# A change to a kernel

A Trainium2 kernel in raw Bass. Each change is traced through the code before it is run; then its result is given, and at the end why.

## The inputs

From the reference program:

~~~python
kernel_name = 'mk_flamingo_gated_d1_seqx_r2_e57c05'
~~~

The reference program's inputs, by name, type and shape:

~~~text
x: float32 [8, 100, 512]
ctx_1024: float32 [8, 722, 512]
mask_BxS2_bk0: bool [8, 722]
g_xattn: float32 [1]
g_ffn: float32 [1]
L0_xattn_Wq: float32 [512, 32]
L0_xattn_bq: float32 [32]
L0_xattn_Wk: float32 [512, 32]
L0_xattn_bk: float32 [32]
L0_xattn_Wv: float32 [512, 32]
L0_xattn_bv: float32 [32]
L0_xattn_Wout: float32 [512, 512]
L0_xattn_bout: float32 [512]
L0_ffn_router_w: float32 [8, 512]
L0_ffn_w13: float32 [8, 512, 2048]
L0_ffn_w2: float32 [8, 1024, 512]
~~~

## The kernel

This version passes the check below. Parts that the changes do not touch are left out, as marked.

~~~python
from contextlib import ExitStack
import concourse.bass as bass
from concourse import mybir
ALU = mybir.AluOpType
ACT = mybir.ActivationFunctionType
F32 = mybir.dt.float32
F32R = mybir.dt.float32r
I32 = mybir.dt.int32
U32 = mybir.dt.uint32
U8 = mybir.dt.uint8
AX = mybir.AxisListType
P = 128
# ... lines 13 to 16 left out
def gated_block(nc, x, xT, ctx_in, mask, smalls, Wout, bout, w13, w2, out):
    NB, SQ, H = x.shape
    SK = ctx_in.shape[3]
    D = 32
    E, NQ, _, UW = w13.shape
    HC = H // P
    QW = UW // HC // 2
    I = NQ * QW
    IC = I // P
# ... lines 26 to 28 left out
    VW = 2 * D
    CAP = -(-T // P) * P
    ROWS = E * CAP + P
    TILES = 2 * T // P + E + 1
    QC = QW // P
    W_UNITS = 2 * NQ + 2
    NO_TOKEN = 1 << 12
    QR = D + E
    O_K, O_V, O_BQ, O_KVB, O_G = HC * QR, HC * QR + HC * D, HC * QR + 2 * HC * D, HC * QR + 2 * HC * D + D, HC * QR + 2 * HC * D + D + 1
    NSM = smalls.shape[1]
    assert NQ * 2 * QW * 4 <= 8192 and 4 * D == P and NSM == O_G + 2
    mask = mask.bitcast(U8).rearrange("(p n) -> p n", p=P)
    es = ExitStack()
    with es:
        def sem(name):
            return es.enter_context(nc.semaphore(name))
        def sb(stack, name, shape, dt=F32):
            return stack.enter_context(nc.sbuf_tensor(name, shape, dt))
        xn2_d = nc.dram_tensor("xn2_d", [T, H], F32).ap()
        lists_d = nc.dram_tensor("lists_d", [ROWS, 2], I32).ap()
        out_rows = out.rearrange("b s d -> (b s) d")
        turnA = es.enter_context(nc.psum_tensor("turnA", [P, 1024], F32))
        turnB = es.enter_context(nc.psum_tensor("turnB", [P, 1024], F32))
        kvp = es.enter_context(nc.psum_tensor("kvp", [P, 1024], F32))
        scp = es.enter_context(nc.psum_tensor("scp", [P, 1024], F32))
        outp = turnA[:, 0:512]
        vP = turnA[:, 0:KT * D]
        qr = turnA[0:SQ, 512:512 + VW + E]
# ... lines 57 to 59 left out
        qTp = kvp[0:VW, 800:800 + SQ]
        rank = turnB[0:SQ, 900:900 + E]
        ident = sb(es, "ident", [P, P])
        ones = sb(es, "ones", [P, P])
        stage13 = sb(es, "stage13", [P, NQ, HC, 2 * QW])
        stage2 = sb(es, "stage2", [P, IC, H])
        w13h = sb(es, "w13h", [P, NQ, HC, 2 * QW], F32R)
        w13l = sb(es, "w13l", [P, NQ, HC, 2 * QW], F32R)
# ... lines 68 to 73 stand in the diff
        x_t = [sb(a, f"x_t{i}", [SQ, H]) for i in range(NX)]
        xT_t = [sb(a, f"xT_t{i}", [P, HC, SQ]) for i in range(NT)]
        mask_u = sb(a, "mask_u", [P, NB * KT], U8)
        mask_f = sb(a, "mask_f", [P, NB * KT])
        emask = sb(a, "emask", [P, NB, KT])
# ... lines 79 to 81 left out
        vn = [sb(a, f"vn{i}", [P, KT, VW]) for i in range(2)]
        qn = sb(a, "qn", [SQ, VW])
        qT = [sb(a, f"qT{i}", [VW, SQ]) for i in range(2)]
        la = [sb(a, f"la{i}", [SQ, E]) for i in range(3)]
        lg = [sb(a, f"lg{i}", [SQ, E]) for i in range(2)]
        headT = sb(a, "headT", [P, SQ])
        x2 = [sb(a, f"x2{i}", [SQ, H]) for i in range(2)]
# ... lines 89 to 95 stand in the diff
        inv_h = sb(a, "inv_h", [P, P])
        sel = sb(a, "sel", [P, D])
        g_t = sb(a, "g_t", [P, 2])
        tri = sb(a, "tri", [SQ, SQ])
        before8 = sb(a, "before8", [E, E + 1])
        tok = sb(a, "tok", [SQ, NB], I32)
        e_int = sb(a, "e_int", [SQ, E], I32)
        e_num = sb(a, "e_num", [SQ, E])
        e_off = sb(a, "e_off", [E, 1], I32)
        e_offf = sb(a, "e_offf", [E, 1])
        t_int = sb(a, "t_int", [E, TILES], I32)
        t_num = sb(a, "t_num", [E, TILES])
        empty = sb(a, "empty", [P, ROWS // P, 2], I32)
# ... lines 109 to 112 left out
        qx = sb(a, "qx", [SQ, VW])
# ... lines 114 to 127 left out
        both = sb(a, "both", [SQ, E])
        taken = sb(a, "taken", [SQ, NB + 1, E])
# ... lines 130 to 132 left out
        place = sb(a, "place", [SQ, NB, 2], I32)
        entry = sb(a, "entry", [SQ, NB, 2, 2], I32)
        cnt_i = sb(a, "cnt_i", [E, 2], I32)
        nt = sb(a, "nt", [E, 3])
        past = sb(a, "past", [E, TILES])
        ncum = sb(a, "ncum", [E, 1])
# ... lines 139 to 145 stand in the diff
        h_t = sb(es, "h_t", [P, NQ, QW])
# ... lines 147 to 160 stand in the diff
        ln2_stat ln2_aggr rstd2 nmean2 nlmax_done xn2_ready lexp_done
        lmax_done pidx_done idx_cast hot_made both_made taken_made rank_done hr_done place_made
        wgt_sum wgt_eps wgt_rec weight_made
        pool_w pool_held
        cnt_done cnt_int cnt_shift nt_f nt_ready cum_done ncum_copied past_made tilerow_done tiles_ready first_ready
        attn_done""".split()
        S = {n: sem(n) for n in names}
        names2 = """st13_0 st13_1 st13_2 st13_3 st2_0 st2_1
        w_hi w_lo gu_done silu_done h_done ht_done hh_done hl_done y_done y_ready
        list_in gidx_made gathered yw_free ent_kept ent_copied y_added xg_turned xh_done xl_done""".split()
        S.update({n: sem(n) for n in names2})
        block = es.enter_context(nc.Block())
        ROUNDS = range(-1, NB + 3)
        def live(b):
            return 0 <= b < NB
        def ring(name, n, b):
            return S[f"{name}{b % n}"], 16 * (b // n + 1)
        def unit_of(weights, unit):
            gate_up, down = weights
            if unit < 2 * NQ:
                q, r = unit // 2, unit % 2
                rows = slice(r * HC // 2, (r + 1) * HC // 2)
                return gate_up[:, q, rows, :]
            u = unit - 2 * NQ
# ... lines 185 to 194 left out
        def _(sp):
            def load_x(b):
                sp.dma_start(x_t[b % NX][:], x[b]).then_inc(S[f"x_in{b % NX}"], 16)
            def load_xT(b):
                sp.dma_start(xT_t[b % NT][:], xT[b]).then_inc(S[f"xT_in{b % NT}"], 16)
            def load_ctx(b):
                sp.dma_start(ctx_t[b % NC][:], ctx_in[b]).then_inc(S[f"ctx_in{b % NC}"], 16)
            sp.dma_start(sm[:], smalls).then_inc(S["small_in"], 16)
            load_x(0)
            load_xT(0)
            load_ctx(0)
# ... lines 206 to 216 stand in the diff
            sp.wait_ge(S["empty_made"], 1)
            sp.dma_start(lists_d.rearrange("(p r) t -> p r t", p=P), empty[:]).then_inc(S["lists_set"], 16)
            for b in range(3, NB):
                if b >= NX:
                    sp.wait_ge(S["x2_ready"], b - NX + 1)
                load_x(b)
                sp.wait_ge(S["q_done"], b - NT + 1)
                load_xT(b)
                sp.wait_ge(S["proj_done"], b - NC + 1)
                load_ctx(b)
            sp.wait_ge(S["wsum_done"], 1)
            for q in range(NQ):
                sp.dma_start(stage13[:, q, :, :], w13[0, q].rearrange("p (c n) -> p c n", c=HC)).then_inc(S[f"st13_{q}"], 16)
            for u in range(2):
                sp.dma_start(stage2[:, u * IC // 2:(u + 1) * IC // 2, :], w2[0, u].rearrange("p (c n) -> p c n", n=H)
                             ).then_inc(S[f"st2_{u}"], 16)
            sp.wait_ge(S["attn_done"], 4)
            sp.wait_ge(S["gathered"], 16)
            with sp.Fori(1, E) as e:
                for q in range(NQ):
                    sp.wait_ge(S["w_lo"], e * W_UNITS - W_UNITS + 2 * q + 2)
                    sp.dma_start(stage13[:, q, :, :], w13[bass.ds(e, 1), q].rearrange("o p (c n) -> p (o c) n", c=HC)
                                 ).then_inc(S[f"st13_{q}"], 16)
                for u in range(2):
                    sp.wait_ge(S["w_lo"], e * W_UNITS - 1 + u)
                    sp.dma_start(stage2[:, u * IC // 2:(u + 1) * IC // 2, :],
                                 w2[bass.ds(e, 1), u].rearrange("o p (c n) -> p (o c) n", n=H)
                                 ).then_inc(S[f"st2_{u}"], 16)
        @block.tensor
        def _(pe):
            def query(b):
                pe.wait_ge(*ring("xT_in", NT, b))
                if b >= 3:
                    pe.wait_ge(S["lg_made"], b - 2)
                for c in range(HC):
                    mm = pe.matmul(qr, xT_t[b % NT][:, c, :], wqr[:, c, :], start=(c == 0), stop=(c == HC - 1))
                mm.then_inc(S["q_done"], 1)
            def turn_query(b):
                pe.wait_ge(S["q_fixed"], 2 * (b + 1))
                pe.transpose(qTp, qn[:], ident[0:SQ, 0:SQ]).then_inc(S["q_turned"], 1)
            def project(b):
                pe.wait_ge(*ring("ctx_in", NC, b))
                pe.wait_ge(S["qT_copied"], b + 1)
                for step in range(HC // 2):
                    for k0, k1 in ((0, 512), (512, SK)):
                        for strip in range(4):
                            c = step + HC // 2 * (strip % 2)
                            o = (O_K if strip < 2 else O_V) + c * D
                            mm = pe.matmul(kvp[strip * D:(strip + 1) * D, k0:k1], sm[:, o:o + D],
                                           ctx_t[b % NC][:, c, k0:k1], start=(step == 0), stop=(step == HC // 2 - 1))
                mm.then_inc(S["proj_done"], 1)
            def turn_prob(b):
# ... lines 269 to 271 left out
                for k in range(KT):
                    o = k // 3 * 512 + k % 3 * SQ
                    mm = pe.transpose(turnB[:, o:o + SQ], prob[b % 2][:, k * P:(k + 1) * P], ident[0:SQ, 0:SQ])
# ... lines 275 to 280 stand in the diff
                    mm = pe.matmul(vP[:, k * D:(k + 1) * D], kv[b % 2][VW:2 * VW, k * P:(k + 1) * P], sel[VW:2 * VW, :],
                                   start=True, stop=True)
                mm.then_inc(S["v_turned"], 1)
            def scores(b):
                for k0, k1 in ((0, 512), (512, SK)):
                    mm = pe.matmul(scp[0:SQ, k0:k1], qT[b % 2][:], kv[b % 2][0:VW, k0:k1], start=True, stop=True)
                mm.then_inc(S["scores_done"], 1)
            def heads(b):
                pe.wait_ge(S["probT_copied"], b + 1)
# ... lines 290 to 295 stand in the diff
                        mm = pe.matmul(hd[strip * VW:(strip + 1) * VW, :], vn[b % 2][:, k, :], probT[:, k, :],
                                       start=(step == 0), stop=(step == KT // 2 - 1))
                mm.then_inc(S["head_done"], 1)
# ... lines 299 to 301 left out
                pe.matmul(rank, tri[:], both[:], start=True, stop=False)
                pe.matmul(rank, ones[0:SQ, 0:SQ], taken[:, b, :], start=False, stop=True).then_inc(S["rank_done"], 1)
            def outputs(b):
                pe.wait_ge(S["head_copied"], b + 1)
                pe.matmul(l9, headT[:], wx9[:], start=True, stop=True).then_inc(S["low_done"], 1)
# ... lines 307 to 328 stand in the diff
                mm = pe.matmul(small8, inv_h[:], sm[:, c * QR:(c + 1) * QR], start=(c == 0), stop=(c == HC - 1))
            mm.then_inc(S["wmean_done"], 1)
# ... lines 331 to 341 stand in the diff
                    query(i + 1)
# ... lines 343 to 354 stand in the diff
                    outputs(i - 1)
            pe.wait_ge(S["taken_made"], NB + 1)
            pe.wait_ge(S["kv_copied"], NB)
            pe.matmul(kvp[0:E, 800:801], taken[:, NB, :], ones[0:SQ, 0:1], start=True, stop=True).then_inc(S["cnt_done"], 1)
# ... lines 359 to 364 left out
            pe.wait_ge(S["hr_done"], 2 * NB)
            pe.wait_ge(S["x2_ready"], NB)
            pe.drain().then_inc(S["attn_done"], 1)
            def turn_x(t):
                pe.wait_ge(S["gathered"], 16 * t + 16)
                for c in range(HC):
                    mm = pe.transpose(scp[:, c * P:(c + 1) * P], xg[:, c * P:(c + 1) * P], ident[:])
                mm.then_inc(S["xg_turned"], 1)
            def gate_up(t, q, e):
                if q == 0:
                    pe.wait_ge(S["xl_done"], t + 1)
                pe.wait_ge(S["h_done"], NQ * t + q + 1)
                region = (turnA, turnB)[q // 2][:, (q % 2) * 512:(q % 2) * 512 + 2 * QW]
                terms = ((xTh, w13h), (xTl, w13h), (xTh, w13l))
                for c in range(HC):
                    if c % (HC // 2) == 0:
                        pe.wait_ge(S["w_lo"], e * W_UNITS + 2 * q + c // (HC // 2) + 1)
                    for i, (xp, wp) in enumerate(terms):
                        mm = pe.matmul(region, xp[:, c, :], wp[:, q, c, :], start=(c == 0 and i == 0), stop=(c == HC - 1 and i == 2))
                mm.then_inc(S["gu_done"], 1)
            def turn_h(t, q):
                pe.wait_ge(S["h_done"], NQ * t + NQ + q + 1)
                pe.wait_ge(S["hl_done"], NQ * t + q + 3)
                for j in range(QC):
                    mm = pe.transpose(kvp[:, (q % 2) * 512 + j * P:(q % 2) * 512 + (j + 1) * P],
                                      h_t[:, q, j * P:(j + 1) * P], ident[:])
                mm.then_inc(S["ht_done"], 1)
            def down(t, q, e):
                if q == 0:
                    pe.wait_ge(S["y_ready"], t + 1)
                if q % 2 == 0:
                    pe.wait_ge(S["w_lo"], e * W_UNITS + 2 * NQ + 1 + q // 2)
                pe.wait_ge(S["hl_done"], NQ * t + NQ + q + 1)
                terms = ((hTh, w2h), (hTl, w2h), (hTh, w2l))
                for j in range(QC):
                    for i, (hp, wp) in enumerate(terms):
                        mm = pe.matmul(scp[:, 512:512 + H], hp[:, q, j * P:(j + 1) * P], wp[:, q * QC + j, :],
                                       start=(q == 0 and j == 0 and i == 0), stop=(q == NQ - 1 and j == QC - 1 and i == 2))
                if q == NQ - 1:
                    mm.then_inc(S["y_done"], 1)
# ... lines 405 to 425 left out
        def _(act):
            act.wait_ge(S["small_in"], 16)
            act.activation(g_t[:], sm[:, O_G:O_G + 2], ACT.Tanh).then_inc(S["tanh_done"], 1)
            act.wait_ge(S["mask_made"], 1)
            act.activation(emask[:].rearrange("p b k -> p (b k)"), mask_f[:], ACT.Exp).then_inc(S["emask_made"], 1)
            def softmax_exp(b):
# ... lines 432 to 435 left out
                act.activation(prob[b % 2][:, 0:SK], scp[0:SQ, 0:SK], ACT.Exp, bias=sig[:, 2:3], scale=sig[:, 1:2]
# ... lines 437 to 443 left out
            def copy_probT(b):
# ... lines 445 to 447 left out
                act.activation(probT[:].rearrange("p (a k) s -> p a (k s)", a=2),
                               turnB[:].rearrange("p (a n) -> p a n", a=2)[:, :, 0:KT // 2 * SQ], ACT.Copy
                               ).then_inc(S["probT_copied"], 1)
            def normalise2(b):
                act.wait_ge(S["nmean2"], b + 1)
                if b >= 2:
                    act.wait_ge(S[f"xn2_put{b % 2}"], 16 * (b // 2))
                act.activation(xn2[b % 2][:], x2[b % 2][:], ACT.Identity, bias=rs2[:, 1:2], scale=rs2[:, 0:1]
                               ).then_inc(S["xn2_ready"], 1)
                act.wait_ge(S["xn2_ready"], b + 1)
                act.dma_start(xn2_d[b * SQ:(b + 1) * SQ, :], xn2[b % 2][:]).then_inc(S[f"xn2_put{b % 2}"], 16)
            def logit_exp(b):
# ... lines 460 to 462 left out
                act.activation(e8[:], ltop[:], ACT.Exp, bias=rs2[:, 2:3], scale=rs2[:, 0:1], accum_out=e8s[:]
                               ).then_inc(S["lexp_done"], 1)
            def copy_head(b):
                act.wait_ge(S["head_done"], b + 1)
                if b >= 1:
                    act.wait_ge(S["out_done"], b)
                act.activation(headT[:], hd, ACT.Copy).then_inc(S["head_copied"], 1)
# ... lines 470 to 482 stand in the diff
                if unit >= 2 * NQ:
                    act.wait_ge(S[f"st2_{unit - 2 * NQ}"], e * 16 + 16)
                if last is not None:
                    if unit < 2 * NQ:
                        act.wait_ge(S["gu_done"], NQ * last + NQ + unit // 2 + 1)
                    else:
                        act.wait_ge(S["y_done"], last + 2)
                dst, src = unit_of((w13h, w2h), unit), unit_of((stage13, stage2), unit)
                act.activation(dst, src, ACT.Copy).then_inc(S["w_hi"], 1)
# ... lines 492 to 516 stand in the diff
                act.activation(xTh[:], scp[:, 0:H].rearrange("p (c s) -> p c s", c=HC), ACT.Copy).then_inc(S["xh_done"], 1)
            def silu(t, q):
                act.wait_ge(S["gu_done"], NQ * t + NQ + q + 1)
                act.wait_ge(S["h_done"], NQ * t + q + 3)
                region = (turnA, turnB)[q // 2][:, (q % 2) * 512:(q % 2) * 512 + QW]
                act.activation(sg[q % 2][:], region, ACT.Silu).then_inc(S["silu_done"], 1)
            def h_hi(t, q):
                act.wait_ge(S["ht_done"], NQ * t + NQ + q + 1)
                act.wait_ge(S["y_done"], t + 1)
                act.activation(hTh[:, q, :], kvp[:, (q % 2) * 512:(q % 2) * 512 + QW], ACT.Copy).then_inc(S["hh_done"], 1)
            act.wait_ge(S["attn_done"], 4)
            act.wait_ge(S["tiles_ready"], 1)
            act.activation(sg[0][:, 0:1], ident[:, 0:1], ACT.Silu)
            def y_out(t):
# ... lines 531 to 533 left out
                act.activation(yw[:], scp[:, 512:512 + H], ACT.Copy, scale=ent[:, 1:2].bitcast(F32)
                               ).then_inc(S["y_ready"], 1)
            def tile(t, e_next):
                def split(*units):
                    if e_next is not None:
                        for unit in units:
                            split_hi(e_next, unit, t)
# ... lines 541 to 556 left out
            for unit in (8, 9):
                split_hi(0, unit, None)
# ... lines 559 to 564 left out
            t0, t1 = tiles_of(act, E - 1)
            with act.Fori(t0, t1) as t:
                tile(t, None)
        @block.vector
# ... lines 569 to 575 stand in the diff
                dve.memset(wx9[VW * r + D:VW * r + D + 1, E:E + 1], 1.0).then_inc(S["pick_made"], 1)
            dve.wait_ge(S["ident_made"], 1)
            dve.tensor_reduce(sel[:], ident[:].rearrange("p (j m) -> p m j", m=D), AX.X, ALU.add).then_inc(S["sel_made"], 1)
            def ln1_stats(b):
# ... lines 580 to 585 left out
            def fix_query(b):
# ... lines 587 to 590 left out
                dve.scalar_tensor_tensor(out=qn[:].rearrange("p (r d) -> p r d", r=2), in0=qr[:, 0:VW].rearrange("p (r d) -> p r d", r=2),
                                         scalar=rs1[b % 2][:, 0:1],
                                         in1=sm[0:SQ, O_BQ:O_BQ + D].unsqueeze(1).to_broadcast([SQ, 2, D]),
                                         op0=ALU.mult, op1=ALU.add).then_inc(S["q_fixed"], 1)
                dve.tensor_copy(la[b % 3][:], qr[:, VW:VW + E]).then_inc(S["q_fixed"], 1)
            def make_values(b):
# ... lines 597 to 603 stand in the diff
                                  emask[:, b, :].unsqueeze(2).to_broadcast([P, KT, D]), ALU.mult).then_inc(S["v_made"], 1)
            def score_stats(b):
                dve.wait_ge(S["scores_done"], b + 1)
# ... lines 607 to 613 left out
            def finish_sigma(b):
                dve.wait_ge(S["sig_root"], b + 1)
                if b >= 1:
                    dve.wait_ge(S["exp_done"], b)
                dve.tensor_scalar(sig[:, 3:4], sig[:, 0:1], (SK / (SK - 1)) ** 0.5, SIGMA_EPS, ALU.mult, ALU.add).then_inc(S["sig_sum"], 1)
                dve.wait_ge(S["sig_sum"], b + 1)
                dve.reciprocal(sig[:, 1:2], sig[:, 3:4]).then_inc(S["sig_rec"], 1)
                dve.wait_ge(S["sig_rec"], b + 1)
                dve.tensor_scalar(sig[:, 2:3], lns[:, 0:1], sig[:, 1:2], -1.0, ALU.mult, ALU.mult).then_inc(S["sig_ready"], 1)
            def raw_logits(b):
                dve.wait_ge(S["low_done"], b + 1)
                if b >= 1:
                    dve.wait_ge(S["x2_ready"], b)
                dve.reciprocal(gs[:], l9[:, E:E + 1]).then_inc(S["gs_made"], 1)
                dve.wait_ge(S["gs_made"], b + 1)
                dve.scalar_tensor_tensor(out=lg[b % 2][:], in0=l9[:, 0:E], scalar=gs[:, 0:1], in1=la[b % 3][:],
                                         op0=ALU.mult, op1=ALU.add).then_inc(S["lg_made"], 1)
            def choose(b):
                dve.wait_ge(S["lg_made"], b + 1)
                if b >= 1:
                    dve.wait_ge(S["lexp_done"], b)
                    dve.wait_ge(S["nlmax_done"], b)
                dve.max(ltop[:], lg[b % 2][:]).then_inc(S["lmax_done"], 1)
                dve.wait_ge(S["lmax_done"], b + 1)
                dve.max_index(pidx[:], ltop[:], lg[b % 2][:]).then_inc(S["pidx_done"], 1)
                dve.wait_ge(S["pidx_done"], b + 1)
                dve.tensor_copy(idxf[:], pidx[:, 0:2]).then_inc(S["idx_cast"], 1)
                dve.wait_ge(S["idx_cast"], b + 1)
                if b == 0:
                    dve.wait_ge(S["iotas_made"], 1)
                for k in range(2):
                    dve.tensor_scalar(hot[:, k, :], e_num[:], idxf[:, k:k + 1], None, ALU.is_equal).then_inc(S["hot_made"], 1)
                dve.wait_ge(S["hot_made"], 2 * (b + 1))
                if b >= 1:
                    dve.wait_ge(S["rank_done"], b)
                dve.tensor_tensor(both[:], hot[:, 0, :], hot[:, 1, :], ALU.add).then_inc(S["both_made"], 1)
                dve.wait_ge(S["both_made"], b + 1)
                dve.wait_ge(S["taken_made"], b + 1)
                dve.tensor_tensor(taken[:, b + 1, :], taken[:, b, :], both[:], ALU.add).then_inc(S["taken_made"], 1)
            def add_attention(b):
                dve.wait_ge(S["out_done"], b + 1)
                if b >= 2:
                    dve.wait_ge(S[f"out_put{b % 2}"], 16 * (b // 2))
                    dve.wait_ge(S["xn2_ready"], b - 1)
                dve.scalar_tensor_tensor(out=x2[b % 2][:], in0=outp[0:SQ, :], scalar=gs[:, 0:1], in1=x_t[b % NX][:],
                                         op0=ALU.mult, op1=ALU.add).then_inc(S["x2_ready"], 1)
                dve.wait_ge(S["x2_ready"], b + 1)
                dve.bn_stats(bn2[:], x2[b % 2][:]).then_inc(S["ln2_stat"], 1)
                dve.wait_ge(S["ln2_stat"], b + 1)
                if b >= 1:
                    dve.wait_ge(S["nmean2"], b)
                dve.bn_aggr(ln2[:], bn2[:]).then_inc(S["ln2_aggr"], 1)
            def make_places(b):
                dve.wait_ge(S["rank_done"], b + 1)
                for k in range(2):
                    dve.tensor_tensor_reduce(out=hr[:, k, :], in0=rank, in1=hot[:, k, :], scale=1.0,
                                             scalar=0.0, op0=ALU.mult, op1=ALU.add, accum_out=place_f[:, k:k + 1]
                                             ).then_inc(S["hr_done"], 1)
                dve.wait_ge(S["hr_done"], 2 * (b + 1))
                dve.tensor_copy(place[:, b, :], place_f[:]).then_inc(S["place_made"], 1)
            def make_weights(b):
                dve.wait_ge(S["lexp_done"], b + 1)
                dve.tensor_tensor(wgt[:, 0:1], e8[:, 0:1], e8[:, 1:2], ALU.add).then_inc(S["wgt_sum"], 1)
                dve.wait_ge(S["wgt_sum"], b + 1)
                dve.scalar_tensor_tensor(out=wgt[:, 1:2], in0=e8s[:], scalar=TOPK_EPS, in1=wgt[:, 0:1],
                                         op0=ALU.mult, op1=ALU.add).then_inc(S["wgt_eps"], 1)
                dve.wait_ge(S["wgt_eps"], b + 1)
                dve.reciprocal(wgt[:, 2:3], wgt[:, 1:2]).then_inc(S["wgt_rec"], 1)
                dve.wait_ge(S["wgt_rec"], b + 1)
                if b == 0:
                    dve.wait_ge(S["tokens_set"], 1)
                dve.tensor_scalar(entry[:, b, :, 1].bitcast(F32), e8[:, 0:2], wgt[:, 2:3], g_t[0:SQ, 1:2], ALU.mult, ALU.mult
                                  ).then_inc(S["weight_made"], 1)
            def split_lo(e, unit):
# ... lines 688 to 698 stand in the diff
            dve.wait_ge(S["wmean_done"], 1)
            dve.wait_ge(S["small_in"], 16)
            raw = sm[:, 0:HC * QR].rearrange("p (c n) -> p c n", c=HC)
            for r in range(2):
                dve.tensor_tensor(wqr[:, :, r * D:(r + 1) * D], raw[:, :, 0:D], small8[:, 0:D].unsqueeze(1).to_broadcast([P, HC, D]),
                                  ALU.subtract).then_inc(S["wqr_made"], 1)
            dve.tensor_tensor(wqr[:, :, VW:VW + E], raw[:, :, D:QR], small8[:, D:QR].unsqueeze(1).to_broadcast([P, HC, E]),
# ... lines 706 to 711 stand in the diff
                if live(i + 1):
# ... lines 713 to 734 stand in the diff
            dve.wait_ge(S["nt_f"], 1)
            dve.tensor_copy(cnt_i[:, 0:1], nt[:, 0:1]).then_inc(S["cnt_int"], 1)
            dve.wait_ge(S["cnt_int"], 1)
# ... lines 738 to 741 left out
            dve.tensor_scalar(nt[:, 2:3], nt[:, 1:2], -float(P), float(CAP), ALU.mult, ALU.add).then_inc(S["nt_f"], 1)
# ... lines 743 to 745 left out
            dve.tensor_scalar(last_tile[:], scp[0:1, 512:512 + E + 1], -1.0, None, ALU.add).then_inc(S["first_ready"], 1)
            dve.wait_ge(S["ncum_copied"], 1)
            dve.wait_ge(S["nt_f"], 2)
            dve.tensor_scalar(past[:], t_num[:], ncum[:, 0:1], nt[:, 2:3], ALU.is_ge, ALU.mult).then_inc(S["past_made"], 1)
# ... lines 750 to 758 stand in the diff
            dve.sem_inc(S["hl_done"], NQ)
            dve.sem_inc(S["y_done"], 1)
            dve.sem_inc(S["y_ready"], 1)
            dve.sem_inc(S["yw_free"], 1)
            def x_lo(t):
                dve.wait_ge(S["xh_done"], t + 1)
                dve.tensor_tensor(xTl[:], scp[:, 0:H].rearrange("p (c s) -> p c s", c=HC), xTh[:].bitcast(F32), ALU.subtract
                                  ).then_inc(S["xl_done"], 1)
            def h_mul(t, q):
                dve.wait_ge(S["silu_done"], NQ * t + q + 1)
                dve.wait_ge(S["ht_done"], NQ * t + q + 1)
                region = (turnA, turnB)[q // 2][:, (q % 2) * 512 + QW:(q % 2) * 512 + 2 * QW]
                dve.tensor_tensor(h_t[:, q, :], region, sg[q % 2][:], ALU.mult).then_inc(S["h_done"], 1)
            def h_lo(t, q):
                dve.wait_ge(S["hh_done"], NQ * t + q + 1)
                dve.tensor_tensor(hTl[:, q, :], kvp[:, (q % 2) * 512:(q % 2) * 512 + QW], hTh[:, q, :].bitcast(F32), ALU.subtract
                                  ).then_inc(S["hl_done"], 1)
            dve.wait_ge(S["attn_done"], 4)
            def tile(t, e_next):
                def split(*units):
                    if e_next is not None:
                        for unit in units:
                            split_lo(e_next, unit)
# ... lines 782 to 809 left out
        def _(pool):
# ... lines 811 to 815 left out
            link(pool.memset(ident[:], 0.0))
            pool.affine_select(out=ident[:], in_=ident[:], compare_op=ALU.not_equal, fill=1.0, base=0,
# ... lines 818 to 820 left out
            def norm1(b):
                pool.wait_ge(S["ln1_aggr"], b + 1)
                if b >= 2:
                    pool.wait_ge(S["q_fixed"], 2 * (b - 1))
                link(pool.tensor_scalar(ve[:, 0:1], ln1[b % 2][:, 1:2], LN_EPS, None, ALU.add))
                pool.tensor_tensor(rs1[b % 2][:], ve[:, 0:1], half[:, 0:1], ALU.pow).then_inc(S["rstd1"], 1)
            def norm2(b):
                pool.wait_ge(S["ln2_aggr"], b + 1)
                if b >= 1:
                    pool.wait_ge(S["xn2_ready"], b)
                    pool.wait_ge(S["lexp_done"], b)
                link(pool.tensor_scalar(ve[:, 1:2], ln2[:, 1:2], LN_EPS, None, ALU.add))
                pool.tensor_tensor(rs2[:, 0:1], ve[:, 1:2], half[:, 0:1], ALU.pow).then_inc(S["rstd2"], 1)
                pool.wait_ge(S["rstd2"], b + 1)
                pool.tensor_scalar(rs2[:, 1:2], ln2[:, 0:1], rs2[:, 0:1], -1.0, ALU.mult, ALU.mult).then_inc(S["nmean2"], 1)
                pool.wait_ge(S["lmax_done"], b + 1)
                pool.tensor_scalar(rs2[:, 2:3], ltop[:, 0:1], rs2[:, 0:1], -1.0, ALU.mult, ALU.mult).then_inc(S["nlmax_done"], 1)
# ... lines 838 to 841 left out
                pool.tensor_tensor(sig[:, 0:1], lns[:, 1:2], half[:, 1:2], ALU.pow).then_inc(S["sig_root"], 1)
            def scatter(b):
                pool.wait_ge(S["place_made"], b + 1)
# ... lines 845 to 852 stand in the diff
                if b == 0:
                    pool.wait_ge(S["emask_made"], 1)
                if b >= 2:
                    pool.wait_ge(S["head_done"], b - 1)
                pool.tensor_copy(vn[b % 2][:, :, D:D + 1], emask[:, b, :].unsqueeze(2)).then_inc(S["vsum_set"], 1)
            norm1(0)
            for j in range(2):
# ... lines 860 to 873 stand in the diff
                    mark_sums(i)
                    sigma(i)
                if i == -1:
# ... lines 877 to 884 left out
                    link(pool.iota(tok[:], [[SQ, NB]], base=0, channel_multiplier=1))
# ... lines 886 to 890 left out
                    pool.tensor_scalar(taken[0:1, 0, :], e_num[0:1, :], float(CAP), None, ALU.mult).then_inc(S["taken_made"], 1)
                    link(pool.iota(e_off[:], [[0, 1]], base=P - 1, channel_multiplier=-CAP))
                    link(pool.tensor_copy(e_offf[:], e_off[:]))
                    link(pool.iota(t_int[:], [[1, TILES]], base=0, channel_multiplier=0))
                    link(pool.tensor_copy(t_num[:], t_int[:]))
                    pool.sem_inc(S["tokens_set"], 1)
# ... lines 897 to 912 stand in the diff
                pool.indirect_dma_start(xg[:], None, xn2_d, bass.IndirectOffsetOnAxis(gidx[:], 0)).then_inc(S["gathered"], 16)
            def entries_stay(t):
                pool.tensor_copy(ent_now[:], ent_next[:]).then_inc(S["ent_kept"], 1)
# ... lines 916 to 919 left out
            def add_rows(t):
                hold(S["y_ready"], t + 2)
                pool.indirect_dma_start(out_rows, bass.IndirectOffsetOnAxis(ent[:, 0:1], 0), yw[:], None,
                                        bounds_check=T - 1, oob_is_err=False, compute_op=ALU.add
# ... lines 924 to 931 stand in the diff
            entries_pass(0)
            n_tiles = pool.value_load(first_tile[0:1, E:E + 1], min_val=E, max_val=TILES - 1)
            with pool.Fori(1, n_tiles) as t:
                entries_stay(t)
                hold(S["xg_turned"], t + 1)
                fetch(t + 1)
# ... lines 938 to 942 left out
def kernel(**inputs):
# ... lines 944 to 962 left out
    laid = {
# ... lines 964 to 969 left out
        "bout": raw["L0_xattn_bout"],
# ... lines 971 to 983 left out
~~~

## The check

Each version is built for the chip and then run in the instruction-level simulator with its race detector on. The run must end, and the outputs must be finite and agree with the reference within bounds. A version can fail by a data race, a semaphore race, a deadlock, NaN or inf, wrong values, a read of memory that it has not written, or a refusal by the build. The simulator fills memory that was never written with NaN and refuses most reads of bytes that still belong to an earlier tile.

## Change 1, to the kernel above

~~~diff
--- before.py
+++ after.py
@@ -68,6 +68,9 @@
         first_tile = sb(es, "first_tile", [1, E + 1], I32)
         last_tile = sb(es, "last_tile", [1, E + 1], I32)
         tile_row = sb(es, "tile_row", [1, TILES], I32)
+        xg = sb(es, "xg", [P, H])
+        ent_next = sb(es, "ent_next", [P, 2], I32)
+        gidx = sb(es, "gidx", [P, 1], I32)
         a = ExitStack()
         NC, NX, NT = 3, 6, 3
         ctx_t = [sb(a, f"ctx_t{i}", [P, HC, SK]) for i in range(NC)]
@@ -89,7 +92,7 @@
         xn2 = [sb(a, f"xn2{i}", [SQ, H]) for i in range(2)]
         sm = sb(a, "sm", [P, NSM])
         wqr = sb(a, "wqr", [P, HC, VW + E])
-        wraw = sb(a, "wraw", [P, H])
+        bout_r = sb(a, "bout_r", [1, H])
         wsum = sb(a, "wsum", [P, H])
         wsumT = sb(a, "wsumT", [P, HC, P])
         wx9 = sb(a, "wx9", [P, E + 1])
@@ -139,7 +142,6 @@
         a.close()
         w2h = sb(es, "w2h", [P, IC, H], F32R)
         w2l = sb(es, "w2l", [P, IC, H], F32R)
-        xg = sb(es, "xg", [P, H])
         xTh = sb(es, "xTh", [P, HC, P], F32R)
         xTl = sb(es, "xTl", [P, HC, P], F32R)
         sg = [sb(es, f"sg{i}", [P, QW]) for i in range(2)]
@@ -147,14 +149,12 @@
         hTh = sb(es, "hTh", [P, NQ, QC * P], F32R)
         hTl = sb(es, "hTl", [P, NQ, QC * P], F32R)
         yw = sb(es, "yw", [P, H])
-        ent_next = sb(es, "ent_next", [P, 2], I32)
         ent_now = sb(es, "ent_now", [P, 2], I32)
         ent = sb(es, "ent", [P, 2], I32)
-        gidx = sb(es, "gidx", [P, 1], I32)
         names = """x_in0 x_in1 x_in2 x_in3 x_in4 x_in5 xT_in0 xT_in1 xT_in2 ctx_in0 ctx_in1 ctx_in2 small_in wout_in bout_in mask_in
         lists_set lists_put0 lists_put1 out_put0 out_put1 xn2_put0 xn2_put1
         ident_made ones_made inv_made sel_made zero_made iotas_made empty_made mask_made emask_made tanh_done tokens_set
-        wmean_done wqr_made wraw_zero wsum_done wraw_set wsum_made wsum_turned wsumT_copied wrw_done pick_made wx9_made
+        wmean_done wqr_made wout_added wsum_done wsum_made wsum_turned wsumT_copied wrw_done pick_made wx9_made
         ln1_stat ln1_aggr rstd1 q_done q_scaled q_fixed q_turned qT_copied
         proj_done kv_copied v_turned v_made vsum_set scores_done sstat s_aggr sig_root sig_sum sig_rec sig_ready exp_done
         prob_turned probT_copied head_done head_copied low_done gs_made lg_made out_done x2_ready
@@ -206,11 +206,9 @@
             sp.dma_start(mask_u[:], mask).then_inc(S["mask_in"], 16)
             load_x(1)
             load_xT(1)
+            sp.dma_start(bout_r[:], bout.rearrange("(o d) -> o d", o=1)).then_inc(S["bout_in"], 16)
+            load_ctx(1)
             sp.dma_start(stage2[:, 0:HC, :], Wout.rearrange("(c p) n -> p c n", p=P)).then_inc(S["wout_in"], 16)
-            sp.wait_ge(S["wraw_zero"], 1)
-            for r in range(2):
-                sp.dma_start(wraw[VW * r + D:VW * r + D + 1, :], bout.rearrange("(o d) -> o d", o=1)).then_inc(S["bout_in"], 16)
-            load_ctx(1)
             load_x(2)
             load_xT(2)
             load_ctx(2)
@@ -275,6 +273,10 @@
                 mm.then_inc(S["prob_turned"], 1)
             def turn_values(b):
                 pe.wait_ge(S["kv_copied"], b + 1)
+                if b == 0:
+                    pe.wait_ge(S["zero_made"], 1)
+                if b == 1:
+                    pe.wait_ge(S["wsumT_copied"], 1)
                 if b >= 2:
                     pe.wait_ge(S["x2_ready"], b - 1)
                 for k in range(KT):
@@ -290,6 +292,8 @@
                 pe.wait_ge(S["v_made"], b + 1)
                 pe.wait_ge(S["vsum_set"], b + 1)
                 pe.wait_ge(S["q_fixed"], 2 * min(b + 3, NB))
+                if b >= 1:
+                    pe.wait_ge(S["lg_made"], b)
                 for step in range(KT // 2):
                     for strip in range(2):
                         k = strip * KT // 2 + step
@@ -307,22 +311,24 @@
                 pe.wait_ge(S["v_made"], min(b + 2, NB))
                 pe.matmul(outp[0:SQ, :], headT[:], wsum[:], start=True, stop=True).then_inc(S["out_done"], 1)
             def sum_weights():
-                pe.wait_ge(S["wout_in"], 16)
+                pe.wait_ge(S["wout_added"], 3)
+                pe.wait_ge(S["bout_in"], 16)
                 pe.wait_ge(S["v_made"], 1)
-                for c in range(HC):
-                    for r in range(2):
-                        mm = pe.matmul(outp[r * VW:r * VW + D, :], sel[:], stage2[:, c, :], start=(c == 0), stop=(c == HC - 1))
+                for r in range(2):
+                    pe.matmul(outp[r * VW:r * VW + D, :], sel[:], stage2[:, HC, :], start=True, stop=True)
+                    mm = pe.matmul(outp[r * VW + D:(r + 1) * VW, :], ident[0:1, 0:D], bout_r[:], start=True, stop=True)
                 mm.then_inc(S["wsum_done"], 1)
+            def turn_weights():
                 pe.wait_ge(S["wsum_made"], 1)
                 for c in range(HC):
-                    mm = pe.transpose(turnB[:, c * P:(c + 1) * P], wsum[:, c * P:(c + 1) * P], ident[:])
+                    mm = pe.transpose(outp[:, c * P:(c + 1) * P], wsum[:, c * P:(c + 1) * P], ident[:])
                 mm.then_inc(S["wsum_turned"], 1)
+            def route_weights():
                 pe.wait_ge(S["wsumT_copied"], 1)
-                pe.wait_ge(S["q_fixed"], 4)
+                pe.wait_ge(S["q_fixed"], 6)
                 for c in range(HC):
                     mm = pe.matmul(small8[:, 0:E], wsumT[:, c, :], wqr[:, c, VW:VW + E], start=(c == 0), stop=(c == HC - 1))
                 mm.then_inc(S["wrw_done"], 1)
-                pe.wait_ge(S["wx9_made"], 1)
             pe.wait_ge(S["inv_made"], 1)
             pe.wait_ge(S["small_in"], 16)
             for c in range(HC):
@@ -331,11 +337,12 @@
             pe.wait_ge(S["ident_made"], 1)
             pe.wait_ge(S["ones_made"], 1)
             pe.wait_ge(S["sel_made"], 1)
-            pe.wait_ge(S["zero_made"], 1)
             pe.wait_ge(S["wqr_made"], 3)
             for i in ROUNDS:
                 if live(i):
                     project(i)
+                if i == 1:
+                    turn_weights()
                 if live(i - 1):
                     turn_prob(i - 1)
                 if live(i + 1):
@@ -343,12 +350,15 @@
                 if live(i):
                     turn_values(i)
                     scores(i)
+                if i == 0:
+                    sum_weights()
+                if i == 1:
+                    route_weights()
+                    pe.wait_ge(S["wx9_made"], 1)
                 if live(i - 1):
                     heads(i - 1)
                 if live(i + 1):
                     turn_query(i + 1)
-                if i == 0:
-                    sum_weights()
                 if live(i - 2):
                     ranks(i - 2)
                 if live(i - 1):
@@ -470,13 +480,16 @@
             def copy_qT(b):
                 act.wait_ge(S["q_turned"], b + 1)
                 act.activation(qT[b % 2][:], qTp, ACT.Copy, scale=float(H) ** -0.5).then_inc(S["qT_copied"], 1)
-            def wsum_steps():
+            def scale_weights():
                 act.wait_ge(S["wsum_done"], 1)
-                act.wait_ge(S["wraw_zero"], 1)
-                for r in range(2):
-                    act.activation(wraw[r * VW:r * VW + D, :], outp[r * VW:r * VW + D, :], ACT.Copy).then_inc(S["wraw_set"], 1)
+                act.wait_ge(S["tanh_done"], 1)
+                act.activation(wsum[:], outp, ACT.Copy, scale=g_t[:, 0:1]).then_inc(S["wsum_made"], 1)
+            def copy_turned_weights():
                 act.wait_ge(S["wsum_turned"], 1)
-                act.activation(wsumT[:].rearrange("p c s -> p (c s)"), turnB[:, 0:HC * P], ACT.Copy).then_inc(S["wsumT_copied"], 1)
+                act.activation(wsumT[:].rearrange("p c s -> p (c s)"), outp, ACT.Copy).then_inc(S["wsumT_copied"], 1)
+            def store_x2(b):
+                act.wait_ge(S["x2_ready"], b + 1)
+                act.dma_start(out[b], x2[b % 2][:]).then_inc(S[f"out_put{b % 2}"], 16)
             def split_hi(e, unit, last):
                 if unit < 2 * NQ and unit % 2 == 0:
                     act.wait_ge(S[f"st13_{unit // 2}"], e * 16 + 16)
@@ -492,25 +505,30 @@
             for i in ROUNDS:
                 if live(i - 1):
                     softmax_exp(i - 1)
-                if live(i - 2):
-                    act.wait_ge(S["x2_ready"], i - 1)
-                    act.dma_start(out[i - 2], x2[i % 2][:]).then_inc(S[f"out_put{i % 2}"], 16)
                 if live(i):
+                    if live(i - 2):
+                        store_x2(i - 2)
                     copy_kv(i)
+                if i == 1:
+                    copy_turned_weights()
                 if live(i - 1):
                     copy_probT(i - 1)
+                if i == NB:
+                    copy_head(i - 1)
                 if live(i - 2):
+                    if i >= NB:
+                        store_x2(i - 2)
                     normalise2(i - 2)
                     logit_exp(i - 2)
-                if live(i - 1):
+                if live(i - 1) and i < NB:
                     copy_head(i - 1)
+                if i == 0:
+                    scale_weights()
                 if live(i + 1):
                     copy_qT(i + 1)
-                if i == 0:
-                    wsum_steps()
-                if i == NB + 1:
-                    for unit in range(0, 2 * NQ):
-                        split_hi(0, unit, None)
+            act.drain().then_inc(S["attn_done"], 1)
+            for unit in range(0, 2 * NQ):
+                split_hi(0, unit, None)
             act.drain().then_inc(S["attn_done"], 1)
             def x_hi(t):
                 act.wait_ge(S["xg_turned"], t + 1)
@@ -569,7 +587,6 @@
         def _(dve):
             dve.memset(inv_h[:], 1.0 / H).then_inc(S["inv_made"], 1)
             dve.memset(ones[:], 1.0).then_inc(S["ones_made"], 1)
-            dve.memset(wraw[:], 0.0).then_inc(S["wraw_zero"], 1)
             dve.memset(wx9[:], 0.0).then_inc(S["pick_made"], 1)
             dve.wait_ge(S["pick_made"], 1)
             for r in range(2):
@@ -597,7 +614,6 @@
                 dve.wait_ge(S["v_turned"], b + 1)
                 if b == 0:
                     dve.wait_ge(S["emask_made"], 1)
-                    dve.wait_ge(S["zero_made"], 1)
                 if b >= 2:
                     dve.wait_ge(S["head_done"], b - 1)
                 dve.tensor_tensor(vn[b % 2][:, :, 0:D], vP.rearrange("p (k d) -> p k d", d=D),
@@ -688,11 +704,13 @@
                 dve.wait_ge(S["w_hi"], e * W_UNITS + unit + 1)
                 lo, raw, hi = (unit_of(w, unit) for w in ((w13l, w2l), (stage13, stage2), (w13h, w2h)))
                 dve.tensor_tensor(lo, raw, hi.bitcast(F32), ALU.subtract).then_inc(S["w_lo"], 1)
-            def wsum_steps():
-                dve.wait_ge(S["wraw_set"], 2)
-                dve.wait_ge(S["bout_in"], 32)
-                dve.wait_ge(S["tanh_done"], 1)
-                dve.tensor_scalar(wsum[:], wraw[:], g_t[:, 0:1], None, ALU.mult).then_inc(S["wsum_made"], 1)
+            def add_wout():
+                dve.wait_ge(S["wout_in"], 16)
+                for j in range(2):
+                    dve.tensor_tensor(stage2[:, HC + j, :], stage2[:, 2 * j, :], stage2[:, 2 * j + 1, :], ALU.add).then_inc(S["wout_added"], 1)
+                dve.wait_ge(S["wout_added"], 2)
+                dve.tensor_tensor(stage2[:, HC, :], stage2[:, HC, :], stage2[:, HC + 1, :], ALU.add).then_inc(S["wout_added"], 1)
+            def copy_low_weights():
                 dve.wait_ge(S["wrw_done"], 1)
                 dve.wait_ge(S["pick_made"], 3)
                 dve.tensor_copy(wx9[:, 0:E], small8[:, 0:E]).then_inc(S["wx9_made"], 1)
@@ -706,6 +724,8 @@
                               ALU.subtract).then_inc(S["wqr_made"], 1)
             ln1_stats(0)
             for i in ROUNDS:
+                if i == NB + 1:
+                    break
                 if live(i - 2):
                     choose(i - 2)
                     add_attention(i - 2)
@@ -713,22 +733,26 @@
                     fix_query(i + 1)
                 if live(i):
                     make_values(i)
+                if i == 0:
+                    add_wout()
                 if live(i + 2):
                     ln1_stats(i + 2)
                 if live(i):
                     score_stats(i)
-                if i == 0:
-                    wsum_steps()
+                if i == 1:
+                    copy_low_weights()
                 if live(i - 2):
                     make_places(i - 2)
+                if live(i):
+                    finish_sigma(i)
+                if live(i - 2) and i < NB:
                     make_weights(i - 2)
                 if live(i - 1):
                     raw_logits(i - 1)
-                if live(i):
-                    finish_sigma(i)
-                if i == NB + 1:
-                    for unit in range(0, 2):
-                        split_lo(0, unit)
+            choose(NB - 1)
+            make_weights(NB - 2)
+            add_attention(NB - 1)
+            make_places(NB - 1)
             dve.wait_ge(S["cnt_done"], 1)
             dve.wait_ge(S["iotas_made"], 1)
             dve.tensor_tensor(nt[:, 0:1], kvp[0:E, 800:801], e_offf[:], ALU.add).then_inc(S["nt_f"], 1)
@@ -750,9 +774,10 @@
             dve.wait_ge(S["tilerow_done"], 1)
             dve.scalar_tensor_tensor(out=tile_row[:], in0=t_num[0:1, :], scalar=float(P), in1=scp[0:1, 0:TILES],
                                      op0=ALU.mult, op1=ALU.add).then_inc(S["tiles_ready"], 1)
-            for unit in range(2, 2 * NQ):
+            make_weights(NB - 1)
+            dve.drain().then_inc(S["attn_done"], 1)
+            for unit in range(0, 2 * NQ):
                 split_lo(0, unit)
-            dve.drain().then_inc(S["attn_done"], 1)
             dve.sem_inc(S["gu_done"], NQ)
             dve.sem_inc(S["h_done"], NQ)
             dve.sem_inc(S["ht_done"], NQ)
@@ -845,8 +870,6 @@
                 pool.wait_ge(S["weight_made"], b + 1)
                 pool.wait_ge(S["lists_set"], 16)
                 for k in range(2):
-                    if b >= 1:
-                        pool.wait_ge(S[f"lists_put{k}"], 16 * b)
                     pool.indirect_dma_start(lists_d, bass.IndirectOffsetOnAxis(place[:, b, k:k + 1], 0),
                                             entry[:, b, k, :], None).then_inc(S[f"lists_put{k}"], 16)
             def mark_sums(b):
@@ -860,14 +883,16 @@
                 link(pool.memset(kv[j][:, SK:KP], 0.0))
                 link(pool.memset(prob[j][:, SK:KP], 0.0))
                 link(pool.memset(vn[j][:, :, D:VW], 0.0))
-            pool.memset(headT[:], 0.0).then_inc(S["zero_made"], 1)
+            pool.sem_inc(S["zero_made"], 1)
             pool.wait_ge(S["mask_in"], 16)
             pool.tensor_scalar(mask_f[:], mask_u[:], MASK_TERM, None, ALU.mult).then_inc(S["mask_made"], 1)
             for i in ROUNDS:
-                if live(i - 2):
+                if live(i - 2) and i <= NB:
                     norm2(i - 2)
                 if live(i - 3):
                     scatter(i - 3)
+                if i == NB + 1:
+                    norm2(i - 2)
                 if live(i + 2):
                     norm1(i + 2)
                 if live(i):
@@ -897,16 +922,19 @@
                     pool.sem_inc(S["iotas_made"], 1)
             for k in range(2):
                 pool.wait_ge(S[f"lists_put{k}"], 16 * NB)
-                pool.wait_ge(S[f"xn2_put{k}"], 16 * NB // 2)
-                pool.wait_ge(S[f"out_put{k}"], 16 * NB // 2)
-            pool.drain().then_inc(S["attn_done"], 1)
-            pool.wait_ge(S["attn_done"], 4)
             def hold(s, value):
                 pool.wait_ge(s, value)
                 pool.sem_inc(S["pool_held"], 1)
             def fetch(t):
                 row = pool.value_load(tile_row[0:1, bass.ds(t, 1)], min_val=0, max_val=ROWS - P)
                 pool.dma_start(ent_next[:], lists_d[bass.ds(row, P), :]).then_inc(S["list_in"], 16)
+                gather(t)
+            def fetch_first():
+                pool.dma_start(ent_next[:], lists_d[0:P, :]).then_inc(S["list_in"], 16)
+                for k in range(2):
+                    pool.wait_ge(S[f"xn2_put{k}"], 16 * NB // 2)
+                gather(0)
+            def gather(t):
                 hold(S["list_in"], 16 * t + 16)
                 pool.tensor_scalar(gidx[:], ent_next[:, 0:1], float(T - 1), None, ALU.min).then_inc(S["gidx_made"], 1)
                 hold(S["gidx_made"], t + 1)
@@ -924,8 +952,12 @@
                                         ).then_inc(S["y_added"], 16)
                 pool.wait_ge(S["y_added"], 16 * t + 16)
                 pool.sem_inc(S["yw_free"], 1)
+            fetch_first()
+            for k in range(2):
+                pool.wait_ge(S[f"out_put{k}"], 16 * NB // 2)
+            pool.drain().then_inc(S["attn_done"], 1)
+            pool.wait_ge(S["attn_done"], 4)
             pool.wait_ge(S["tiles_ready"], 1)
-            fetch(0)
             entries_stay(0)
             hold(S["xg_turned"], 1)
             fetch(1)
~~~

### Trace

1. Hunks in order.
- SBUF: `xg`, `ent_next`, `gidx` move ahead of region `a`; `wraw` becomes `bout_r` [1, H].
- Semaphores: `wraw_zero`, `wraw_set` go; `wout_added` comes.
- SP: one bout load, ctx 1 before Wout.
- PE: `turn_values` gets waits at b=0 and b=1; `heads` waits `lg_made`; `sum_weights` is split in three over rounds 0 and 1, the first two parts in `outp` (turnA bank 0).
- ACT: `scale_weights`, `copy_turned_weights`, `store_x2`; the last `copy_head` moves; a drain is added before the unit splits.
- DVE: `add_wout`, `copy_low_weights`; the last rounds are unrolled; the drain moves before `split_lo`.
- Pool: headT memset gone, `lists_put` waits gone, `fetch_first` gathers tile 0 before `attn_done`.

2. Space and names. `bout_r` replaces `wraw` byte for byte per partition (fewer partitions save nothing). What is held during attention grows by at least H*4 + 12 bytes. The total cannot be formed from printed lines. `xg` no longer overlays attention buffers, which the early gather needs.

3. Is headT or wsum partly unwritten? `copy_head` copies all of `hd`, two strips of VW=64, so 128 partitions. `sum_weights` writes outp rows 0-31 and 64-95 from `sel`, and 32-63 and 96-127 from `ident[0:1, 0:D]`, that is bout in the first row and zeros after. `scale_weights` copies all 128 rows. Every row is written.

4. `add_wout`: with NQ=4 and QW at most 256, taking IC=8 and HC=4 it writes stage2 columns 4 and 5 from pairs (0,1) and (2,3), then 4 += 5 after `wout_added` 2. PE waits for 3. The w2 load into stage2 waits `wsum_done`, which follows. Ordered.

5. Rounds 0 and 1 in bank 0. `sum_weights` waits `v_made` 1, so DVE has read vP. ACT scales after `wsum_done`; `turn_weights` waits `wsum_made`; `copy_turned_weights` waits `wsum_turned`; `turn_values(1)` waits `wsumT_copied`. ACT's `copy_kv(1)` needs `project(1)`, which needs `copy_qT(1)`, after `turn_query(1)`; none needs `turn_values(1)`. `route_weights` wants `q_fixed` 6, given by `fix_query(2)` early in DVE round 1. No cycle.

6. `zero_made` is now a `sem_inc` with no engine work. It follows `link(...)` memsets; link's body is left out, so whether it waits cannot be read here.

7. Removed `lists_put` waits: indirect writes to lists_d may now overlap in flight. Ranks give each entry its own row, and the entry buffers are per b. `fetch_first` waits 16*NB on both semaphores before reading. Closed by those two waits.

8. The moved `copy_head`. What waits went with the old position? Old ACT order at round NB: softmax_exp(NB-1), `act.wait_ge(S["x2_ready"], i - 1)` = NB-1, store, copy_probT, normalise2, logit_exp, copy_head(NB-1). So `head_copied` NB implied that add_attention(NB-2) had finished. New order at round NB: softmax_exp(NB-1), copy_probT(NB-1), copy_head(NB-1), then `store_x2(NB-2)`. That implication is gone.

9. Did anything depend on it? PE `outputs(NB-1)` waits `head_copied` NB, writes l9, waits `v_made` min(NB+1, NB) = NB, then writes `outp[0:SQ, :]`. DVE add_attention(NB-2) reads the same outp. In a middle round b, `v_made` b+2 comes from make_values(b+1), which DVE issues after add_attention(b-1), so the read is ordered. For b=NB-1 the clamp leaves make_values(NB-1) of round NB-1, which follows only add_attention(NB-3).

10. Other chains to PE in round NB. `heads(NB-1)` waits `lg_made` NB-1, from raw_logits(NB-2) in DVE round NB-1, which waits `x2_ready` NB-2. `turn_values(NB-1)` waits `x2_ready` NB-2. `copy_head(NB-1)` waits `head_done` NB and `out_done` NB-1, which is the producer of the value and not its reader. The first waits of `ranks` are left out; its data come from choose(NB-2), which DVE runs before add_attention(NB-2), so waits on those data would not cover the read. No printed line gives PE `x2_ready` NB-1 before the matmul. After choose, DVE's read of outp and PE's write of it are unordered: the write can spoil x2 of NB-2, and the Trainium skill's PSUM page says a TensorE write and a VectorE read at once on one bank and quadrant raise a collision.

11. DVE tail: choose(NB-1) wants `lexp_done` NB-1 from logit_exp(NB-2) in ACT round NB; make_weights(NB-2) follows and lets Pool's scatter(NB-2) go before norm2(NB-1), whose input add_attention(NB-1) does not need that scatter. No cycle in the printed lines.

12. `attn_done` count. PE 1, DVE 1, Pool 1, but ACT now increments before the splits and again at the unchanged drain after them: 5. All waits still ask for 4. ACT twice, PE and Pool could meet a wait without DVE; or ACT's second increment may land unordered with Pool's wait. That is a semaphore race, but it is reached after the attention rounds.

13. Two faults stand. The bank 0 race in round NB comes first in time and rests on a lost `x2_ready` wait; unseen lines in `ranks`, `turn_prob` or `softmax_exp` could still close it. The five increments against a wait of 4 come later and remain as the second candidate. The forecast is failure by a data race on outp, with a semaphore race next in line.

Verdict before the run: it fails with a data race (chance of passing: 7 in 100).

### Result

The version failed with a data race.

~~~text
PsumBankConflict: PSUM bank conflict (core 0): PE WRITE(turnA) and the earlier DVE READ(turnA) both use PSUM bank 0, partitions 0-31, and nothing orders them: the earlier instruction is DVE instruction #237 and engine PE is only synchronized with DVE instructions through #235.
Prior Instruction I-1894 : DVE TensorScalarPtr wait:S[xn2_ready]>=5 out=[dt.float32@x20_set:[[512, 100], [1, 512]]] in=[dt.float32@turnA_set:[[1024, 100], [1, 512]], dt.float32@gs_set:[[1, 100], [1, 1]], dt.float32@x_t0_set:[[512, 100], [1, 512]]] op0=AluOpType.mult reverse0=False op1=AluOpType.add reverse1=False apply_transpose=False is_tensor_scalar_addr=False is_scalar_tensor_tensor=True is_tensor_tensor_scan=False negate_second_output=False  update:S[x2_ready]++1
Current Instruction I-682 :  PE Matmult wait:S[v_made]>=8 out=[dt.float32@turnA_set:[[1024, 100], [1, 512]]] in=[dt.float32@wsum_set:[[512, 128], [1, 512]], dt.float32@headT_set:[[100, 128], [1, 100]]] start_tensor_calc=True stop_tensor_calc=True tile_size=(128, 128) tile_position=(0, 0)  update:S[out_done]++1
~~~

## Trying a fix

Step 10 names it: b=6 read (`xn2_ready`>=5) and b=7 write (`v_made`>=8, NB=8) meet in turnA bank 0. The write needs `x2_ready` 7; waiting there keeps `copy_head` early. Step 12's fifth `attn_done` increment also goes: the later ACT drain, leaving the change's early one.

~~~diff
--- before.py
+++ after.py
@@ -310,4 +310,6 @@
                 pe.matmul(l9, headT[:], wx9[:], start=True, stop=True).then_inc(S["low_done"], 1)
                 pe.wait_ge(S["v_made"], min(b + 2, NB))
+                if b == NB - 1:
+                    pe.wait_ge(S["x2_ready"], b)
                 pe.matmul(outp[0:SQ, :], headT[:], wsum[:], start=True, stop=True).then_inc(S["out_done"], 1)
             def sum_weights():
@@ -530,5 +532,4 @@
             for unit in range(0, 2 * NQ):
                 split_hi(0, unit, None)
-            act.drain().then_inc(S["attn_done"], 1)
             def x_hi(t):
                 act.wait_ge(S["xg_turned"], t + 1)
~~~

The wait on `x2_ready` 7 orders the matmul after the read of b=6. That read needs only `out_done` 7 and work of earlier PE rounds, so no cycle is seen. Four increments now match every wait for 4, and the splits stay ordered by `w_hi` and `w_lo`. The remaining risk is a second race hidden in the reordered tail, the early gather or left-out lines, which keeps the chance well short of certain. Chance of passing: 77 in 100.

The patched version passed the check.

The run confirms the added `x2_ready` wait; no chip ran the patched version. It cures the race. The `outp` write of `outputs(7)` can no longer overlap the `outp` read of `add_attention(6)`, and ACT's later marker is gone. The drain hunk was never tested alone. The forecast's "needs only `out_done` 7 and work of earlier PE rounds" is too narrow: `add_attention(6)` also waits for ACT's `xn2_ready` 5 and `out_put0` 48.

## Why change 1 failed

The rule comes from the message and the Trainium skill's PSUM page: a TensorE write and a VectorE read of one bank and quadrant must be ordered.

The original kernel was protected through ACT: in round 8, `act.wait_ge(S["x2_ready"], i - 1)`, value 7, stood before `copy_head(7)`, so `head_copied` carried that order to PE.

A chip can be harmed (not run): the page reports status 1004 and wrong read data for an overlap, and the batch 6 output in `outp` could be overwritten before `add_attention(6)` reads it.

The trace in hindsight. Steps 8 and 9 decided it, and both hold. Step 13 left unseen lines in `ranks`, `turn_prob` and `softmax_exp` open; the message settles that nothing in them covers the read. Step 7 misplaces one detail: the two `lists_put` waits for 16 * NB stand ahead of the call to `fetch_first`, whose own waits are on `xn2_put` and, through `gather`, on `list_in` and `gidx_made`; its conclusion holds.

Step 12's recount holds: five increments against waits of 4. The failing run does not show this second fault, and no run tested it alone; the patched version lacks it, having dropped the later ACT drain.

Step 6 rested on `link`, whose body is left out; step 4 took IC=8 as an assumption; step 2 formed no space total.

To carry over. When an instruction whose semaphore another engine waits on is moved ahead of a wait on its own engine, list which other engines got their order through that wait, and recheck clamped counts such as `min(b + 2, NB)` at the final index.
